# A change to a kernel

A Trainium2 kernel in raw Bass. Each change is traced through the code before it is run; then its result is given, and at the end why.

## The inputs

From the reference program:

~~~python
kernel_name = 'mk_conv_preact_d2_conv_nchw256_f6e5a5'
~~~

The reference program's inputs, by name, type and shape:

~~~text
x: float32 [1, 256, 96, 96]
L0_conv_Wq: float32 [256, 256]
L0_conv_bq: float32 [256]
L0_conv_Wk: float32 [256, 256]
L0_conv_bk: float32 [256]
L0_conv_Wv: float32 [256, 256]
L0_conv_bv: float32 [256]
L1_conv_Wc: float32 [256, 256]
L1_conv_bc: float32 [256]
L1_conv_Woff: float32 [4, 2, 256]
L1_conv_boff: float32 [4, 2]
L1_conv_Wwt: float32 [4, 256]
L1_conv_bwt: float32 [4]
~~~

## The kernel

This version passes the check below. Parts that the changes do not touch are left out, as marked.

~~~python
import itertools
from contextlib import ExitStack
import numpy as np
import concourse.bass as bass
from concourse import mybir
F32 = mybir.dt.float32
BF16 = mybir.dt.bfloat16
F32R = mybir.dt.float32r
U32 = mybir.dt.uint32
ALU = mybir.AluOpType
ACT = mybir.ActivationFunctionType
AX_X = mybir.AxisListType.X
ds = bass.ds
P = 128
C, H, W = 256, 96, 96
HW = H * W
CB = C // P
NT = HW // P
GROUPS = 32
PER_GROUP = C // GROUPS
EPS = 1e-5
HEADS = 4
NFLOW = 3 * HEADS
NPROJ = C + NFLOW
LEVELS = 255.0
ROUND = 1.5 * 2.0 ** 23
CHUNK = 512
NCH = HW // CHUNK
# ... lines 29 to 52 left out
def shape_constants():
# ... lines 54 to 79 left out
    group = np.zeros((P, P), np.float32)
# ... lines 81 to 87 left out
    grid = np.zeros((P, NT, NFLOW), np.float32)
# ... lines 89 to 96 left out
def build(nc, x, WqT, bq, WvT, bv, WpT, bp, out):
# ... lines 98 to 102 left out
    with ExitStack() as ctx:
        def sb(name, shape, dt=F32):
            return ctx.enter_context(nc.sbuf_tensor(name, shape, dt))
        def sem(name):
            return ctx.enter_context(nc.semaphore(name))
        ps = ctx.enter_context(nc.psum_tensor("ps", [P, 8, CHUNK], F32))
        xs = sb("xs", [P, CB, HW])
        ident = sb("ident", [P, P])
        identb = sb("identb", [P, P], BF16)
        group = sb("group", [P, P])
        small = sb("small", [P, 256])
        wp = sb("wp", [P, CB, NPROJ])
        link_sem = sem("link_sem")
        linked = [0]
        def link(eng, ins):
# ... lines 118 to 123 stand in the diff
                col[name] = (sum(w for _, w in col.values()), n)
            a, w = col[name]
            return small[:, a:a + w]
        for nme in ("mean", "var", "rstd", "nmr", "mg", "mn", "sc", "bvp", "mean1", "var1", "rstd1", "nmr1"):
# ... lines 128 to 133 stand in the diff
        with ExitStack() as c0:
            def sb0(name, shape, dt=F32):
                return c0.enter_context(nc.sbuf_tensor(name, shape, dt))
            v = sb0("v", [P, CB, HW])
            pick_mask = sb0("pick_mask", [P, (3 * C + CHUNK) // 2])
# ... lines 139 to 144 left out
            with ExitStack() as c1:
# ... lines 146 to 149 left out
                stats = sb1("stats", [P, CB, NCH, 6])
# ... lines 151 to 188 left out
                cst_ready = sem("cst_ready")
# ... lines 190 to 195 left out
                with nc.Block(no_gpsimd_drain=True) as block:
                    @block.sync
                    def _(sp):
                        n = HW // PIECES
                        for t in range(CB):
                            for i in range(PIECES):
                                sp.dma_start(xs[:, t, i * n:(i + 1) * n], x_c[t][:, i * n:(i + 1) * n]) \
                                    .then_inc(x_landed[t][i], 16)
                                if t == 0 and i == 0:
                                    sp.dma_start(group[:, :], k_["group"]).then_inc(c_landed, 16)
                                    sp.dma_start(ident[:, :], k_["ident"]).then_inc(c_landed, 16)
                        sp.dma_start(wv[:, :, :], WvT.rearrange("(t p) n -> p t n", p=P)).then_inc(w_landed, 16)
                        sp.dma_start(column("bvp"), bv).then_inc(w_landed, 16)
                        sp.dma_start(ana[:, :, :], k_["ana"].bitcast(BF16)).then_inc(ana_landed, 16)
                        sp.dma_start(identb[:, :], k_["identb"].bitcast(BF16)).then_inc(bq_landed, 16)
                        sp.dma_start(wq[:, :, :], WqT.rearrange("(t p) n -> p t n", p=P)).then_inc(bq_landed, 16)
                        sp.dma_start(wp[:, :, :], WpT.rearrange("(t p) n -> p t n", p=P)).then_inc(bq_landed, 16)
                        sp.dma_start(pick, k_["pick"].bitcast(BF16)).then_inc(bq_landed, 16)
                        for r in range(3):
                            sp.dma_start(bq3[r:r + 1, :], bq.rearrange("(a n) -> a n", a=1)).then_inc(bq_landed, 16)
                        sp.dma_start(column("eye3")[0:3, :], k_["ident"][0:3, 0:3]).then_inc(bq_landed, 16)
                        sp.wait_ge(bq_landed, 16 * 8)
                        sp.wait_ge(ana_landed, 16)
                    @block.vector
# ... lines 220 to 225 stand in the diff
                        per = NCH // PIECES
                        for t in range(CB):
                            for i in range(PIECES):
                                dve.wait_ge(x_landed[t][i], 16)
                                for j in range(i * per, (i + 1) * per):
                                    V.bn_stats(stats[:, t, j, :], xs[:, t, j * CHUNK:(j + 1) * CHUNK]).then_inc(stats_done, 1)
                        dve.wait_ge(stats_done, NCH * CB)
                        for t in range(CB):
                            V.bn_aggr(column("mv")[:, 2 * t:2 * t + 2],
                                      stats[:, t, :, :].rearrange("p a b -> p (a b)")).then_inc(mean_in, 1)
                        dve.wait_ge(mean_in, CB)
                        dve.wait_ge(mean_out, 1)
                        mv = column("mv").rearrange("p (t k) -> p k t", k=2)
                        link(dve, V.tensor_copy(column("mg"), ps[:, 7, 0:2]))
                        link(dve, V.tensor_tensor(column("d"), mv[:, 0, :], column("mg"), ALU.subtract))
                        link(dve, V.tensor_tensor(column("mean"), column("d"), column("d"), ALU.mult))
                        V.tensor_tensor(column("e"), column("mean"), mv[:, 1, :], ALU.add).then_inc(var_in, 1)
                        dve.wait_ge(var_out, 1)
                        V.tensor_scalar(column("var"), ps[:, 7, 2:4], EPS, None, ALU.add).then_inc(std_in, 1)
# ... lines 245 to 249 left out
                        for t in range(CB):
                            V.tensor_scalar(wvs[:, t, :], wv[:, t, :], column("rstd")[:, t:t + 1], None,
                                            ALU.mult).then_inc(wvs_ready, 1)
                        dve.wait_ge(norm_ready, 1)
                        dve.wait_ge(bvp_out, 1)
                        V.tensor_tensor(column("bvp"), column("bvp"), ps[:, 7, 4:6], ALU.add).then_inc(bvp_ready, 1)
# ... lines 256 to 276 left out
                        def rounded(n, u):
                            dve.wait_ge(abs_free, n + (CB * NQ + 1))
                            dve.wait_ge(transposed, n + 1)
                            V.tensor_scalar(u_ring[u][:, :], t_ring[u][:, :], -0.5 + 2.0 ** -16, ROUND,
                                            ALU.add, ALU.add).then_inc(u_ready, 1)
                        def q_out(n, u):
                            dve.wait_ge(transposed, n + 3)
                            dve.wait_ge(qt_free, n + 1)
                            V.tensor_scalar(qt_ring[u][:, :, :].rearrange("p a b -> p (a b)"), q_psum(u), -ROUND, None,
                                            ALU.add).then_inc(qt_ready, 1)
# ... lines 287 to 295 left out
                    def _(pool):
                        G = nc.gpsimd
                        done = [0]
                        def chain(ins):
                            done[0] += 1
# ... lines 301 to 307 stand in the diff
                        chain(G.tensor_tensor(bq_rest, bq_rest, bqp[1], ALU.subtract))
                        chain(G.tensor_copy(bqp[2], bq_rest))
                        for i in range(3):
                            o = bq_row if i else bq_sum
                            chain(G.tensor_scalar(o, bqp[i], column("eye3")[0:3, i:i + 1], 0.0, ALU.mult, ALU.add))
# ... lines 313 to 316 left out
                        for t in range(CB):
                            pool.wait_ge(scale_ready, t + 1)
                            with pool.Fori(0, NQ // 2) as j:
                                for u in range(2):
# ... lines 321 to 324 left out
                                    nc.gpsimd.tensor_scalar(t_ring[u][:, :], a_ring[u][:, :], column("less_mn")[:, t:t + 1],
                                                            column("sc")[:, t:t + 1], ALU.add, ALU.mult).then_inc(abs_free, 1)
                    @block.scalar
                    def _(act):
                        S = nc.scalar
                        act.wait_ge(std_in, 1)
                        S.activation(column("std"), column("var"), ACT.Sqrt).then_inc(std_out, 1)
                        def absolute(t, j, u):
                            S.activation(a_ring[u][:, :], xs[:, t, ds(j * (2 * QCH) + u * QCH, QCH)], ACT.Abs,
                                         scale=column("rstd")[:, t:t + 1], bias=column("nmr")[:, t:t + 1]).then_inc(abs_ready, 1)
                        def v_out(n, chunk, ob, slot):
                            act.wait_ge(v_psum, n + 1)
                            S.activation(v[:, ob, ds(chunk * CHUNK, CHUNK)], ps[:, 4 + slot, :], ACT.Identity,
                                         bias=column("bvp")[:, ob:ob + 1]).then_inc(v_free, 1)
# ... lines 339 to 369 left out
                    def _(pe):
                        T = nc.tensor
# ... lines 372 to 398 left out
                        def turn(n, u):
                            pe.wait_ge(u_ready, n + 3)
                            for i in range(QT):
                                m = T.transpose(q_psum(u)[:, i * P:(i + 1) * P], u_ring[u][:, i * P:(i + 1) * P], ident[:, :])
                            m.then_inc(transposed, 1)
                        def v_quarter(n, chunk, i):
                            if i == 0:
                                pe.wait_ge(v_free, n + 2)
                            h, kb = i // 2, i % 2
# ... lines 408 to 411 left out
                        def four_steps(t, j, last=False):
                            for i in range(4):
# ... lines 414 to 419 left out
                                for k in range(QT):
                                    m = T.matmul(coef_psum(t), ana[:, ds(j * (4 * QT) + (i * QT + k), 1), :]
                                                 .rearrange("p a n -> p (a n)"),
                                                 qt_ring[u][:, k, :], start=False, stop=False, skip_group_check=True)
                                m.then_inc(qt_free, 1)
                        def coef_psum(t):
# ... lines 426 to 432 stand in the diff
                            with pe.Fori(0, FOURS - (t == CB - 1)) as j:
                                four_steps(t, j)
# ... lines 435 to 437 left out
            with ExitStack() as c3:
                SLOTS = 3
                stage_all = sb0("stage", [P, SLOTS, 4 * C])
                stage = [[stage_all[:, i, h * 2 * C:(h + 1) * 2 * C].rearrange("p (a c) -> p a c", a=2) for h in range(2)]
# ... lines 442 to 448 stand in the diff
                TPC = CHUNK // P
                LAG = 4
                def chunk_of(n):
                    return n % 3 * ROUNDS + n // 3
                def columns(n):
                    return slice(chunk_of(n) * CHUNK, (chunk_of(n) + 1) * CHUNK)
# ... lines 455 to 476 left out
                s2_ready = sem("s2_ready")
# ... lines 478 to 485 left out
                y_ready = sem("y_ready")
                x1_ready = sem("x1_ready")
                stats1_done = sem("stats1_done")
# ... lines 489 to 494 left out
                STEP_V = [(14, 6), (15, 7), (16, 6), (17, 7)]
                LATE_V = EARLY_V + STEP_V
# ... lines 497 to 503 stand in the diff
                FLOWS = slice(C, C + 2 * HEADS)
                HEADS_COLS = slice(C, NPROJ)
                SKIP = float(2 ** 20)
                PAIRS = NT // 2
                ON_DVE = [[(k, q) for k in range(HEADS) for q in range(n[k])] for n in ((3, 3, 2, 2), (3, 2, 2, 2))]
                ON_PE = [[(k, q) for k in range(HEADS) for q in range(4) if (k, q) not in mine] for mine in ON_DVE]
                ND = [len(mine) for mine in ON_DVE]
                NP = [len(mine) for mine in ON_PE]
                HALF = 5
                TURNS = []
                for t in range(NT + 1):
                    rest = [(t - 1, n) for n in range(HALF, ND[(t - 1) % 2])] if t > 0 else []
                    first = [(t, n) for n in range(HALF)] if t < NT else []
# ... lines 517 to 523 stand in the diff
                GROUP_OF = [g for g, n in enumerate(SIZES) for _ in range(n)]
                UP_FRONT = 3
                FLOWS_AHEAD = 20
                weights = sb3("weights", [P, NT, HEADS, 4])
# ... lines 528 to 534 stand in the diff
                base = sb3("base", [P, MOST, 2 * HEADS])
                off = sb3("off", [P, MOST, 2 * HEADS])
                far = sb3("far", [P, MOST, 2 * HEADS])
                row = sb3("row", [P, MOST, HEADS])
                tent = sb3("tent", [P, 2, MOST, 2 * HEADS])
# ... lines 540 to 573 left out
                sample = [pick_mask[:, 0:CB * 2 * P].rearrange("p (c n) -> p c n", c=CB), sb3("sample1", [P, CB, 2 * P])[:, :, :]]
                grid_landed = sem("grid_landed")
                mean1_in = sem("mean1_in")
# ... lines 577 to 583 stand in the diff
                bias_row_ready = sem("bias_row_ready")
                bias_out = sem("bias_out")
                bias_ready = sem("bias_ready1")
                flow_psum = sem("flow_psum")
                flow_taken = sem("flow_taken")
                off_ready = sem("off_ready")
                index_ready = sem("index_ready")
# ... lines 591 to 608 left out
                def flow_bank(g):
                    return (1, 4, 5)[g] if g < UP_FRONT else 7
# ... lines 611 to 614 left out
                def diags_by(t):
                    return (t // 2) * sum(NP) + sum(NP[:t % 2 + 1])
                with nc.Block(no_gpsimd_drain=True) as block:
# ... lines 618 to 624 stand in the diff
                        sp.dma_start(table[HW:HW + W, C:2 * C], zeros).then_inc(edges_stored, 16)
                        def store(n):
                            u = n % SLOTS
                            for h in range(2):
                                sp.wait_ge(stage_ready, 2 * n + h + 1)
# ... lines 630 to 636 left out
                        for p in range(PAIRS):
                            sp.wait_ge(out_ready, p + 1)
                            sp.dma_start(out_c[:, :, p * 2 * P:(p + 1) * 2 * P], xs[:, :, p * 2 * P:(p + 1) * 2 * P]) \
                                .then_inc(written[p // DONE_PAIRS], 16)
                        for i in range(DONE_GROUPS):
                            sp.wait_ge(written[i], 16 * DONE_PAIRS)
                    @block.gpsimd
                    def _(pool):
                        def synthesis(n):
                            nc.gpsimd.dma_start(syn_ring[n % 2][:, :], k_["syn"][:, columns(n)]).then_inc(syn_landed[n % 2], 16)
                        synthesis(0)
                        synthesis(1)
                        nc.gpsimd.memset(zeros, 0.0).then_inc(zeros_ready, 1)
# ... lines 650 to 655 stand in the diff
                                synthesis(n + 2)
                            if n < LAG:
                                continue
                            pool.wait_ge(y_ready, n - LAG + 1)
                            here = columns(n - LAG)
                            for cb in range(CB):
                                nc.gpsimd.tensor_tensor(xs[:, cb, here], xs[:, cb, here], v[:, cb, here], ALU.add) \
                                    .then_inc(x1_ready, 1)
                        nc.gpsimd.memset(more[:, :, :], 0.0).then_inc(more_filled, 1)
                        for u in range(len(stored)):
                            pool.wait_ge(stored[u], 64 * (NCH // len(stored)))
                        pool.wait_ge(edges_stored, 32)
                        pool.wait_ge(more_filled, 1)
                        for t in range(NT):
                            if t in FIRST:
                                pool.wait_ge(index_ready, GROUP_OF[t] + 1)
# ... lines 672 to 683 left out
                    def _(dve):
# ... lines 685 to 692 left out
                        def square_sums(n):
                            for cb in range(CB):
# ... lines 695 to 697 left out
                                V.tensor_tensor(s2_ring[n % 2][cb][:, :], sq_ring[cb][:, :], ps[:, 2 * cb + 1, :],
                                                ALU.add).then_inc(s2_ready, 1)
# ... lines 700 to 724 left out
                        def product(n):
# ... lines 726 to 729 left out
                            V.scalar_tensor_tensor(v[:, :, columns(n)], ps[:, a:a + 2, :], 1.0, v[:, :, columns(n)],
                                                   ALU.add, ALU.mult).then_inc(y_ready, 1)
                        def stat(n):
                            for cb in range(CB):
                                dve.wait_ge(x1_ready, 2 * n + cb + 1)
                                V.bn_stats(stats[:, cb, n, :], xs[:, cb, columns(n)]).then_inc(stats1_done, 1)
                        square_sums(0)
                        for n in range(NCH):
# ... lines 738 to 746 left out
                            if n >= LAG + 1:
                                stat(n - LAG - 1)
                        maxima(NCH - 1, 1)
                        fold(ROUNDS - 1)
# ... lines 751 to 786 stand in the diff
                            n, t0 = SIZES[g], FIRST[g]
                            r = slice(0, n)
                            dve.wait_ge(flow_psum, t0 + n)
                            both = ps[:, flow_bank(g), 0:n * NFLOW].rearrange("p (t f) -> p t f", f=NFLOW)
# ... lines 791 to 809 stand in the diff
                            logit = pos[:, r, 2 * HEADS:NFLOW]
                            link(dve, V.tensor_reduce(top[:, r], logit, AX_X, ALU.max))
                            V.tensor_tensor(expo[:, r, :], logit, top[:, r, None].broadcast_to([P, n, HEADS]), ALU.subtract) \
                                .then_inc(expo_in, 1)
                        def weigh(g):
                            n, t0 = SIZES[g], FIRST[g]
                            r = slice(0, n)
                            dve.wait_ge(expo_out, g + 1)
                            link(dve, V.tensor_reduce(total[:, r], expo[:, r, :], AX_X, ALU.add))
                            link(dve, V.reciprocal(share[:, r], total[:, r]))
                            link(dve, V.tensor_tensor(expo[:, r, :], expo[:, r, :], share[:, r, None].broadcast_to([P, n, HEADS]),
                                                      ALU.mult))
                            dve.wait_ge(tent_ready, g + 1)
                            for i in range(2):
                                ins = V.tensor_tensor(wy[:, i, r, :], pairs_of(tent[:, i, r, :], 1), expo[:, r, :], ALU.mult)
                            link(dve, ins)
                            for i in range(2):
                                for j in range(2):
                                    ins = V.tensor_tensor(weights[:, t0:t0 + n, :, 2 * i + j], pairs_of(tent[:, i, r, :], 0),
                                                          wy[:, j, r, :], ALU.mult)
# ... lines 830 to 849 stand in the diff
                            if n == 0 or ON_DVE[i][n - 1][0] != k:
                                dve.wait_ge(landed[place_of[t, k]], 16 * use_of[t, k])
# ... lines 852 to 858 left out
                            if n == 0:
                                if p >= 1:
                                    dve.wait_ge(added, added_by(t - 2, ND[i] - 1))
                                V.tensor_scalar(to, corner, weight, None, ALU.mult).then_inc(added, 1)
                            else:
                                dve.wait_ge(added, added_by(t, n - 1))
                                V.scalar_tensor_tensor(to, corner, weight, ps[:, DVE_SUM, i * C:(i + 1) * C],
                                                       ALU.mult, ALU.add).then_inc(added, 1)
# ... lines 867 to 872 left out
                        def result(p):
                            dve.wait_ge(projected, p + 1)
                            here = xs[:, :, p * 2 * P:(p + 1) * 2 * P]
                            V.tensor_tensor(here, ps[:, PROJECT[p % 2], :].rearrange("p (c n) -> p c n", c=CB), here,
                                            ALU.add).then_inc(out_ready, 1)
# ... lines 878 to 900 left out
                    def _(act):
                        S = nc.scalar
                        def v_out(i):
                            chunk, bank = LATE_V[i]
                            act.wait_ge(late_v_psum, i + 1)
                            S.activation(v[:, 1, chunk * CHUNK:(chunk + 1) * CHUNK], ps[:, bank, :], ACT.Identity,
                                         bias=column("bvp")[:, 1:2]).then_inc(late_v_out, 1)
                        def square(n, cb):
                            act.wait_ge(parts_ready, 2 * n + cb + 1)
                            if n >= 1:
                                act.wait_ge(s2_ready, 2 * (n - 1) + cb + 1)
# ... lines 912 to 914 left out
                        def root(n, cb):
                            act.wait_ge(s2_ready, 2 * n + cb + 1)
                            S.activation(s2_ring[n % 2][cb][:, :], s2_ring[n % 2][cb][:, :], ACT.Sqrt).then_inc(root_ready, 1)
# ... lines 918 to 921 left out
                        def leave(n, h):
                            act.wait_ge(x1_turned, 2 * n + h + 1)
                            if h == 0 and n >= SLOTS:
                                act.wait_ge(stored[n % SLOTS], 64 * (n // SLOTS))
                            S.copy(stage[n % SLOTS][h].rearrange("p a c -> p (a c)"), ps[:, 6 + h, :]).then_inc(stage_ready, 1)
# ... lines 927 to 932 left out
                        for n in range(NCH):
# ... lines 934 to 938 left out
                            for h in range(2):
                                if n + 1 < NCH:
                                    root(n + 1, h)
                                if n >= LAG + 1:
# ... lines 943 to 954 stand in the diff
                            if g > 0:
                                act.wait_ge(weights_ready, g)
                            S.activation(tent[:, 0, r, :], off[:, r, :], ACT.Abs).then_inc(dist_ready, 1)
                            S.activation(tent[:, 1, r, :], off[:, r, :], ACT.Abs, bias=column("one")).then_inc(dist_ready, 1)
                            act.wait_ge(expo_in, g + 1)
                            S.activation(expo[:, r, :], expo[:, r, :], ACT.Exp).then_inc(expo_out, 1)
# ... lines 961 to 963 left out
                        def diags(t):
                            if t in FIRST:
                                act.wait_ge(weights_ready, GROUP_OF[t] + 1)
                            if t >= DIAGS:
                                act.wait_ge(combined, t - DIAGS + 1)
                            for n, (k, q) in enumerate(ON_PE[t % 2]):
                                S.activation(diag[t % DIAGS][n], ident[:, :], ACT.Copy, scale=weights[:, t, k, q:q + 1]) \
                                    .then_inc(diag_ready, 1)
                        def diag_sums(t):
                            if t >= DIAGS:
                                act.wait_ge(projected, (t - DIAGS) // 2 + 1)
                            S.activation(diag_sum[t % DIAGS], ident[:, :], ACT.Copy, scale=wsum[:, t:t + 1]).then_inc(sum_ready, 1)
                        def keep(p):
                            act.wait_ge(turned, p + 1)
                            if p >= 2:
                                act.wait_ge(projected, p - 1)
# ... lines 980 to 988 stand in the diff
                                    tents(g)
                            if p + 1 < PAIRS:
                                for t in range(2 * p + 2, 2 * p + 4):
                                    diags(t)
# ... lines 993 to 998 left out
                    def _(pe):
                        T = nc.tensor
                        def v_unit(i):
                            chunk, bank = LATE_V[i]
# ... lines 1003 to 1008 left out
                        def parts(n):
                            pe.wait_ge(syn_landed[n % 2], 16 * (n // 2 + 1))
                            for cb in range(CB):
                                if n >= 1:
                                    pe.wait_ge(s2_ready, 2 * (n - 1) + cb + 1)
# ... lines 1014 to 1028 left out
                        def mask_turn(r):
                            pe.wait_ge(m_ready, r + 1)
                            o = ps[0:SPLITS * BLOCKS, 5, 0:CHUNK // 2].bitcast(BF16)
                            for i in range(TPC):
                                m = T.transpose(o[:, i * P:(i + 1) * P], m_p[:, i, :, :].rearrange("p s b -> p (s b)"), identb[:, :])
# ... lines 1034 to 1040 stand in the diff
                            elif n == 0:
                                pe.wait_ge(late_v_out, len(LATE_V))
                            for cb in range(CB):
                                m = T.matmul(ps[:, spread_banks(n)[cb], :], pick[:, n % 3, cb * P:(cb + 1) * P], mask,
                                             start=True, stop=True)
# ... lines 1046 to 1055 stand in the diff
                                        at = chunk_of(n) * CHUNK + (2 * h + a) * P
                                        m = T.transpose(ps[:, 6 + h, a * C + cb * P:a * C + (cb + 1) * P],
                                                        xs[:, cb, at:at + P], ident[:, :])
                                m.then_inc(x1_turned, 1)
# ... lines 1060 to 1069 left out
                        for n in range(NCH):
# ... lines 1071 to 1079 left out
                            if n >= LAG + 1:
                                turn(n - LAG - 1)
                            if n >= 3 and n % 3 == 0:
# ... lines 1083 to 1092 stand in the diff
                                 start=True, stop=True).then_inc(mean1_out, 1)
                        pe.wait_ge(var1_in, 1)
                        T.matmul(ps[:, 0, 2:4], group[:, :], column("e"), start=True, stop=True).then_inc(var1_out, 1)
                        def flows(t):
                            g = GROUP_OF[t]
                            i = t - FIRST[g]
                            if i == 0 and g >= UP_FRONT:
                                if g == UP_FRONT:
                                    pe.wait_ge(stage_ready, 2 * NCH)
                                else:
                                    pe.wait_ge(flow_taken, g)
                            for kb in range(CB):
# ... lines 1105 to 1126 stand in the diff
                            if t >= 2:
                                pe.wait_ge(joined, t - 1)
                            for n, (k, q) in enumerate(ON_PE[i]):
# ... lines 1130 to 1143 left out
                        def project(p):
# ... lines 1145 to 1148 left out
                            for cb in range(CB):
                                o = ps[:, PROJECT[p % 2], cb * 2 * P:(cb + 1) * 2 * P]
                                for kb in range(CB):
                                    T.matmul(o, wps[:, kb, cb * P:(cb + 1) * P], sample[p % 2][:, kb, :], start=kb == 0, stop=False)
                                for i in range(2):
                                    m = T.matmul(o[:, i * P:(i + 1) * P], bias[:, cb * P:(cb + 1) * P],
# ... lines 1155 to 1161 stand in the diff
                                project(p - 2)
                            combine(2 * p + 1)
                            for t in range(2 * p + FLOWS_AHEAD, min(2 * p + FLOWS_AHEAD + 2, NT)):
                                flows(t)
# ... lines 1166 to 1193 left out
~~~

## The check

Each version is built for the chip and then run in the instruction-level simulator with its race detector on. The run must end, and the outputs must be finite and agree with the reference within bounds. A version can fail by a data race, a semaphore race, a deadlock, NaN or inf, wrong values, a read of memory that it has not written, or a refusal by the build. The simulator fills memory that was never written with NaN and refuses most reads of bytes that still belong to an earlier tile.

## Change 1, to the kernel above

~~~diff
--- before.py
+++ after.py
@@ -118,6 +118,10 @@
             linked[0] += 1
             ins.then_inc(link_sem, 1)
             eng.wait_ge(link_sem, linked[0])
+        def mark(ins):
+            linked[0] += 1
+            ins.then_inc(link_sem, 1)
+            return linked[0]
         col = {}
         def column(name, n=1):
             if name not in col:
@@ -128,6 +132,7 @@
             column(nme, CB)
         for nme in ("d", "e", "std", "mx_", "ptp", "rp", "less_mn"):
             column(nme, CB)
+        column("eps", 1)
         column("mv", 2 * CB)
         column("one", 1)
         column("eye3", 3)
@@ -220,6 +225,7 @@
                     def _(dve):
                         V = nc.vector
                         V.memset(column("one"), 1.0).then_inc(cst_ready, 1)
+                        V.memset(column("eps"), EPS).then_inc(cst_ready, 1)
                         V.memset(ones[:, :], 1.0).then_inc(cst_ready, 1)
                         V.memset(bqs[:, :], 0.0).then_inc(cst_ready, 1)
                         V.memset(mask, 0.0).then_inc(cst_ready, 1)
@@ -301,7 +307,7 @@
                             ins.then_inc(bias_step, 1)
                             pool.wait_ge(bias_step, done[0])
                         pool.wait_ge(bq_landed, 16 * 8)
-                        pool.wait_ge(cst_ready, 4)
+                        pool.wait_ge(cst_ready, 5)
                         chain(G.tensor_copy(bqp[0], bq3[:, :]))
                         chain(G.tensor_tensor(bq_rest, bq3[:, :], bqp[0], ALU.subtract))
                         chain(G.tensor_copy(bqp[1], bq_rest))
@@ -426,7 +432,7 @@
                             return ps[:, 6, t * P:(t + 1) * P]
                         def nothing(t, start):
                             T.matmul(coef_psum(t), mask[:, 0:P], mask[:, 0:P], start=start, stop=not start, skip_group_check=True)
-                        pe.wait_ge(cst_ready, 4)
+                        pe.wait_ge(cst_ready, 5)
                         turn(0, 0)
                         for t in range(CB):
                             nothing(t, True)
@@ -442,7 +448,7 @@
                          for i in range(SLOTS)]
                 stats = sb0("stats1", [P, CB, NCH, 6])
                 ones_row = sb0("ones_row", [P, P])
-                bias_row = sb0("bias_row", [1, NPROJ])
+                bias_row = sb0("bias_row", [P, NPROJ])
                 grid = sb0("grid", [P, NT, NFLOW])
                 zeros = sb0("zeros", [W, C])[:, :]
                 ROUNDS = NCH // 3
@@ -497,7 +503,7 @@
                 def late_v_of(n):
                     return max(0, chunk_of(n) - LATE_V[0][0] + 1)
                 def spread_banks(n):
-                    return (6, 7) if n < NCH - 3 else ((0, 1), (2, 3), (4, 5))[n - (NCH - 3)]
+                    return (6, 7) if n < NCH - LAG else ((0, 1), (2, 3), (4, 5), (0, 1))[n - (NCH - LAG)]
                 def sb3(name, shape, dt=F32):
                     return c3.enter_context(nc.sbuf_tensor(name, shape, dt))
                 QUAD = 4 * C
@@ -517,7 +523,7 @@
                     both = itertools.zip_longest(rest, first)
                     TURNS.append([a for two in both for a in two if a is not None])
                 PLACE = {a: i for i, a in enumerate(itertools.chain(*TURNS))}
-                SIZES = [2, 4, 6] + [12] * 5
+                SIZES = [1, 3, 8] + [12] * 5
                 MOST = max(SIZES)
                 FIRST = [sum(SIZES[:g]) for g in range(len(SIZES))]
                 assert sum(SIZES) == NT
@@ -528,7 +534,8 @@
                 wsum = sb3("wsum", [P, NT])
                 index = sb3("index", [P, NT, HEADS], U32)
                 wps = sb3("wps", [P, CB, NPROJ])
-                nmr_wide = sb3("nmr_wide", [P, CB, P])
+                mg_wide = sb3("mg_wide", [P, CB, P])
+                first_x = sb3("first_x", [P, CB, P])
                 bias = sb3("bias", [P, C])
                 pos = sb3("pos", [P, MOST, NFLOW])
                 low = sb3("low", [P, MOST, 2 * HEADS])
@@ -577,7 +584,8 @@
                 mean1_out = sem("mean1_out")
                 var1_in = sem("var1_in")
                 var1_out = sem("var1_out")
-                std1_in = sem("std1_in")
+                first_ready = sem("first_ready")
+                grid_ready = sem("grid_ready")
                 std1_out = sem("std1_out")
                 wide_ready = sem("wide_ready")
                 wps_ready = sem("wps_ready")
@@ -618,7 +626,7 @@
                     @block.sync
                     def _(sp):
                         sp.dma_start(sel[:, :, :], k_["sel"]).then_inc(sel_landed, 16)
-                        sp.dma_start(bias_row[:, :], bp.rearrange("(a n) -> a n", a=1)).then_inc(grid_landed, 16)
+                        sp.dma_start(bias_row[:, :], bp.rearrange("(a n) -> a n", a=1).broadcast_to([P, NPROJ])).then_inc(grid_landed, 16)
                         sp.dma_start(grid[:, :, :], k_["grid"]).then_inc(grid_landed, 16)
                         sp.wait_ge(zeros_ready, 1)
                         sp.dma_start(table[0:W, 0:C], zeros).then_inc(edges_stored, 16)
@@ -650,6 +658,10 @@
                         pool.wait_ge(grid_landed, 32)
                         nc.gpsimd.tensor_scalar(bias_row[:, FLOWS], bias_row[:, FLOWS], W / (W - 1.0), 0.0, ALU.mult, ALU.add) \
                             .then_inc(bias_row_ready, 1)
+                        pool.wait_ge(bias_row_ready, 1)
+                        nc.gpsimd.tensor_tensor(grid[:, :, :], grid[:, :, :],
+                                                bias_row[:, None, HEADS_COLS].broadcast_to([P, NT, NFLOW]), ALU.add) \
+                            .then_inc(grid_ready, 1)
                         for n in range(NCH + LAG):
                             if n + 2 < NCH:
                                 pool.wait_ge(parts_ready, 2 * n + 2)
@@ -751,36 +763,32 @@
                         for n in range(NCH - LAG, NCH):
                             product(n)
                             stat(n - 1)
-                        stat(NCH - 1)
-                        dve.wait_ge(stats1_done, 2 * NCH)
                         for t in range(CB):
+                            dve.wait_ge(x1_ready, 2 * (NCH - 1) + t + 1)
+                            V.bn_stats(stats[:, t, NCH - 1, :], xs[:, t, columns(NCH - 1)]).then_inc(stats1_done, 1)
+                            dve.wait_ge(stats1_done, 2 * (NCH - 1) + t + 1)
                             V.bn_aggr(column("mv")[:, 2 * t:2 * t + 2], stats[:, t, :, :].rearrange("p a b -> p (a b)")) \
                                 .then_inc(mean1_in, 1)
                         V.memset(ones_row[:, :], 1.0).then_inc(wide_ready, 1)
+                        dve.wait_ge(mean1_in, CB)
                         dve.wait_ge(mean1_out, 1)
-                        dve.wait_ge(mean1_in, CB)
                         mv = column("mv").rearrange("p (t k) -> p k t", k=2)
-                        link(dve, V.tensor_copy(column("mg"), ps[:, 0, 0:2]))
-                        link(dve, V.tensor_tensor(column("d"), mv[:, 0, :], column("mg"), ALU.subtract))
+                        link(dve, V.tensor_tensor(column("d"), mv[:, 0, :], ps[:, 0, 0:2], ALU.subtract))
                         link(dve, V.tensor_tensor(column("mean"), column("d"), column("d"), ALU.mult))
                         V.tensor_tensor(column("e"), column("mean"), mv[:, 1, :], ALU.add).then_inc(var1_in, 1)
-                        dve.wait_ge(var1_out, 1)
-                        V.tensor_scalar(column("var1"), ps[:, 0, 2:4], EPS, None, ALU.add).then_inc(std1_in, 1)
+                        link(dve, V.tensor_scalar(column("mg"), ps[:, 0, 0:2], -1.0, None, ALU.mult))
+                        for t in range(CB):
+                            V.tensor_scalar(first_x[:, t, :], xs[:, t, 0:P], column("mg")[:, t:t + 1], None,
+                                            ALU.add).then_inc(first_ready, 1)
                         dve.wait_ge(std1_out, 1)
-                        link(dve, V.reciprocal(column("rstd1"), column("mean1")))
-                        for t in range(CB):
-                            V.tensor_scalar(wps[:, t, HEADS_COLS], wp[:, t, HEADS_COLS], column("rstd1")[:, t:t + 1], None,
-                                            ALU.mult).then_inc(wps_ready, 1)
-                        link(dve, V.scalar_tensor_tensor(column("nmr1"), column("mg"), -1.0, column("rstd1"), ALU.mult, ALU.mult))
+                        link(dve, V.reciprocal(column("rstd1"), column("std")))
+                        V.tensor_tensor(wps[:, :, HEADS_COLS], wp[:, :, HEADS_COLS],
+                                        column("rstd1")[:, :, None].broadcast_to([P, CB, NFLOW]), ALU.mult).then_inc(wps_ready, 1)
                         dve.wait_ge(wide_ready, 1)
                         for t in range(CB):
-                            V.tensor_scalar(nmr_wide[:, t, :], ones_row[:, :], column("nmr1")[:, t:t + 1], None,
+                            V.tensor_scalar(mg_wide[:, t, :], ones_row[:, :], column("mg")[:, t:t + 1], None,
                                             ALU.mult).then_inc(wide_ready, 1)
-                        dve.wait_ge(grid_landed, 32)
-                        dve.wait_ge(bias_out, 1)
-                        few = SIZES[0]
-                        to_all = ps[:, 2, None, HEADS_COLS]
-                        link(dve, V.tensor_tensor(grid[:, 0:few, :], to_all.broadcast_to([P, few, NFLOW]), grid[:, 0:few, :], ALU.add))
+                        dve.wait_ge(grid_ready, 1)
                         def pairs_of(a, i):
                             return a.rearrange("p t (k c) -> p t k c", c=2)[:, :, :, i]
                         def locate(g):
@@ -791,19 +799,22 @@
                             V.tensor_tensor(pos[:, r, :], both, grid[:, t0:t0 + n, :], ALU.add).then_inc(flow_taken, 1)
                             dve.wait_ge(flow_taken, g + 1)
                             at = pos[:, r, 0:2 * HEADS]
-                            link(dve, V.tensor_scalar(low[:, r, :], at, -0.5, 0.0, ALU.add, ALU.max))
-                            link(dve, V.tensor_scalar(base[:, r, :], low[:, r, :], W - 2.0, ROUND, ALU.min, ALU.add))
+                            below = mark(V.tensor_scalar(low[:, r, :], at, -0.5, 0.0, ALU.add, ALU.max))
+                            beyond = mark(V.tensor_scalar(far[:, r, :], at, float(W), None, ALU.is_gt))
+                            dve.wait_ge(link_sem, below)
+                            rounded = mark(V.tensor_scalar(base[:, r, :], low[:, r, :], W - 2.0, ROUND, ALU.min, ALU.add))
+                            dve.wait_ge(link_sem, beyond)
+                            outside = mark(V.scalar_tensor_tensor(far[:, r, :], at, -1.0, far[:, r, :], ALU.is_lt, ALU.add))
+                            dve.wait_ge(link_sem, rounded)
                             link(dve, V.tensor_scalar(low[:, r, :], base[:, r, :], 1.0, -ROUND, ALU.mult, ALU.add))
+                            link(dve, V.scalar_tensor_tensor(row[:, r, :], pairs_of(low[:, r, :], 1), float(W),
+                                                             pairs_of(low[:, r, :], 0), ALU.mult, ALU.add))
+                            dve.wait_ge(link_sem, outside)
+                            link(dve, V.scalar_tensor_tensor(row[:, r, :], pairs_of(far[:, r, :], 0), SKIP, row[:, r, :],
+                                                             ALU.mult, ALU.add))
+                            V.scalar_tensor_tensor(index[:, t0:t0 + n, :], pairs_of(far[:, r, :], 1), SKIP, row[:, r, :],
+                                                   ALU.mult, ALU.add).then_inc(index_ready, 1)
                             V.tensor_tensor(off[:, r, :], low[:, r, :], at, ALU.subtract).then_inc(off_ready, 1)
-                            V.scalar_tensor_tensor(row[:, r, :], pairs_of(low[:, r, :], 1), float(W), pairs_of(low[:, r, :], 0),
-                                                   ALU.mult, ALU.add)
-                            dve.wait_ge(off_ready, g + 1)
-                            link(dve, V.scalar_tensor_tensor(far[:, r, :], off[:, r, :], 1.0, off[:, r, :], ALU.add, ALU.mult))
-                            link(dve, V.tensor_scalar(far[:, r, :], far[:, r, :], 2.0, SKIP, ALU.is_gt, ALU.mult))
-                            link(dve, V.scalar_tensor_tensor(row[:, r, :], pairs_of(far[:, r, :], 0), float(W), row[:, r, :],
-                                                             ALU.add, ALU.add))
-                            V.tensor_tensor(index[:, t0:t0 + n, :], row[:, r, :], pairs_of(far[:, r, :], 1),
-                                            ALU.add).then_inc(index_ready, 1)
                         def soften(g):
                             n = SIZES[g]
                             r = slice(0, n)
@@ -830,20 +841,27 @@
                             link(dve, ins)
                             V.tensor_reduce(wsum[:, t0:t0 + n], weights[:, t0:t0 + n, :, :].rearrange("p t k q -> p t (k q)"),
                                             AX_X, ALU.add).then_inc(weights_ready, 1)
+                        to_all = ps[:, 2, None, HEADS_COLS]
+                        def shift(a, b):
+                            return V.tensor_tensor(grid[:, a:b, :], to_all.broadcast_to([P, b - a, NFLOW]), grid[:, a:b, :], ALU.add)
+                        up_front = FIRST[UP_FRONT]
                         locate(0)
                         soften(0)
-                        rest = NT - few
-                        V.tensor_tensor(grid[:, few:NT, :], to_all.broadcast_to([P, rest, NFLOW]), grid[:, few:NT, :], ALU.add)
+                        dve.wait_ge(bias_out, 1)
+                        link(dve, shift(SIZES[0], up_front))
                         weigh(0)
+                        locate(1)
+                        soften(1)
                         for t in range(CB):
                             V.tensor_scalar(wps[:, t, 0:C], wp[:, t, 0:C], column("rstd1")[:, t:t + 1], None,
                                             ALU.mult).then_inc(wps_ready, 1)
+                        weigh(1)
                         dve.wait_ge(bias_out, 2)
                         V.tensor_copy(bias[:, :], ps[:, 3, 0:C]).then_inc(bias_ready, 1)
-                        for g in range(1, UP_FRONT):
-                            locate(g)
-                            soften(g)
-                            weigh(g)
+                        link(dve, shift(up_front, NT))
+                        locate(2)
+                        soften(2)
+                        weigh(2)
                         def add(t, n):
                             p, i = t // 2, t % 2
                             k, q = ON_DVE[i][n]
@@ -943,12 +961,14 @@
                                     leave(n - LAG - 1, h)
                             if n < len(STEP_V):
                                 v_out(len(EARLY_V) + n)
+                        for h in range(2):
+                            leave(NCH - LAG - 1, h)
                         mask_out(ROUNDS - 1)
-                        for n in range(NCH - LAG - 1, NCH):
+                        for n in range(NCH - LAG, NCH):
                             for h in range(2):
                                 leave(n, h)
-                        act.wait_ge(std1_in, 1)
-                        S.activation(column("mean1"), column("var1"), ACT.Sqrt).then_inc(std1_out, 1)
+                        act.wait_ge(var1_out, 1)
+                        S.activation(column("std"), ps[:, 0, 2:4], ACT.Sqrt, bias=column("eps")).then_inc(std1_out, 1)
                         def tents(g):
                             r = slice(0, SIZES[g])
                             act.wait_ge(off_ready, g + 1)
@@ -980,9 +1000,8 @@
                             S.copy(sample[p % 2].rearrange("p c n -> p (c n)"), ps[:, TURNED[p % 2], :]).then_inc(sample_ready, 1)
                         for g in range(UP_FRONT):
                             tents(g)
-                            if g == 0:
-                                for t in range(2):
-                                    diags(t)
+                            if g < 2:
+                                diags(g)
                         for p in range(PAIRS + 1):
                             for g in range(UP_FRONT, len(SIZES)):
                                 if max(FIRST[g] // 2 - 4, 0) == p:
@@ -1034,7 +1053,11 @@
                             m.then_inc(m_turned, 1)
                         def spread(n):
                             pe.wait_ge(mask_ready, n // 3 + 1)
-                            if 2 <= n < NCH - 3:
+                            if n >= NCH - LAG:
+                                pe.wait_ge(s2_ready, 2 * NCH)
+                                if n == NCH - 1:
+                                    pe.wait_ge(y_ready, NCH - LAG + 1)
+                            elif n >= 2:
                                 pe.wait_ge(stage_ready, 2 * (n - 2) + 2)
                             elif n == 1:
                                 pe.wait_ge(y_ready, 1)
@@ -1046,10 +1069,10 @@
                             m.then_inc(mask_psum, 1)
                         def turn(n):
                             pe.wait_ge(x1_ready, 2 * n + 2)
-                            if n + 1 < NCH - 3:
+                            if n + 1 < NCH - LAG:
                                 pe.wait_ge(y_ready, n + 2)
                             for h in range(2):
-                                if n >= NCH - 4:
+                                if n >= NCH - LAG - 1:
                                     pe.wait_ge(stage_ready, 2 * (n - 1) + h + 1)
                                 for a in range(2):
                                     for cb in range(CB):
@@ -1083,10 +1106,11 @@
                                 pe.wait_ge(mask_ready, n // 3)
                             queries(n, 1)
                         spread(NCH - LAG)
+                        turn(NCH - LAG - 1)
                         mask_turn(ROUNDS - 1)
                         for n in range(NCH - LAG + 1, NCH):
                             spread(n)
-                        for n in range(NCH - LAG - 1, NCH):
+                        for n in range(NCH - LAG, NCH):
                             turn(n)
                         pe.wait_ge(mean1_in, CB)
                         T.matmul(ps[:, 0, 0:2], group[:, :], column("mv").rearrange("p (t k) -> p k t", k=2)[:, 0, :],
@@ -1105,22 +1129,28 @@
                                 m = T.matmul(ps[:, flow_bank(g), i * NFLOW:(i + 1) * NFLOW], xs[:, kb, t * P:(t + 1) * P],
                                              wps[:, kb, C:NPROJ], start=kb == 0, stop=kb == CB - 1)
                             m.then_inc(flow_psum, 1)
-                        pe.wait_ge(wps_ready, CB)
-                        pe.wait_ge(x1_ready, 2 * NCH)
-                        for t in range(SIZES[0]):
-                            flows(t)
-                        def broadcast_bias(cols, bank):
+                        def broadcast_bias(cols, bank, row):
                             o = ps[:, bank, cols]
                             for kb in range(CB):
-                                T.matmul(o, nmr_wide[:, kb, :], wp[:, kb, cols], start=kb == 0, stop=False)
-                            T.matmul(o, ones_row[0:1, :], bias_row[:, cols], start=False, stop=True).then_inc(bias_out, 1)
+                                m = T.matmul(o, mg_wide[:, kb, :], wps[:, kb, cols], start=kb == 0, stop=kb == CB - 1 and not row)
+                            if row:
+                                m = T.matmul(o, ones_row[0:1, :], bias_row[0:1, cols], start=False, stop=True)
+                            m.then_inc(bias_out, 1)
+                        pe.wait_ge(first_ready, CB)
+                        pe.wait_ge(wps_ready, 1)
+                        for kb in range(CB):
+                            m = T.matmul(ps[:, flow_bank(0), 0:NFLOW], first_x[:, kb, :], wps[:, kb, HEADS_COLS], start=kb == 0,
+                                         stop=kb == CB - 1)
+                        m.then_inc(flow_psum, 1)
                         pe.wait_ge(wide_ready, 1 + CB)
-                        pe.wait_ge(bias_row_ready, 1)
-                        broadcast_bias(HEADS_COLS, 2)
-                        for t in range(SIZES[0], FLOWS_AHEAD):
+                        broadcast_bias(HEADS_COLS, 2, False)
+                        pe.wait_ge(x1_ready, 2 * NCH)
+                        for t in range(1, FLOWS_AHEAD):
                             flows(t)
                             if t == FIRST[1] + SIZES[1] - 1:
-                                broadcast_bias(slice(0, C), 3)
+                                pe.wait_ge(wps_ready, 1 + CB)
+                                pe.wait_ge(bias_row_ready, 1)
+                                broadcast_bias(slice(0, C), 3, True)
                         def combine(t):
                             i = t % 2
                             pe.wait_ge(diag_ready, diags_by(t))
@@ -1155,7 +1185,7 @@
                                                  diag_sum[(2 * p + i) % DIAGS], start=False, stop=i == 1)
                             m.then_inc(projected, 1)
                         pe.wait_ge(bias_ready, 1)
-                        pe.wait_ge(wps_ready, 2 * CB)
+                        pe.wait_ge(wps_ready, 1 + CB)
                         for p in range(PAIRS):
                             combine(2 * p)
                             if p >= 2:
~~~

### Trace

1. The hunks, in order.
- `mark` adds an increment on `link_sem` without a wait. A column `eps` is added, and `cst_ready` goes 4 to 5 in setter and waiters.
- `bias_row` becomes [P, NPROJ] and is filled by a broadcasting DMA. Pool adds it to `grid` (`grid_ready`).
- `spread_banks` puts n=14 in (0,1) and n=17 in (0,1). `spread`, `turn` and `leave` are reordered.
- SIZES becomes [1,3,8,...]. `mg_wide` replaces `nmr_wide`, and `first_x` is new.
- The last statistics, `mg`, `var`, `std` and `wps` are reordered over PSUM bank 0.
- `locate` is rewritten: `far`, `row`, `index`.
- `grid` is shifted in parts; `diags(g)` runs for g<2.
- PE takes tile 0 from `first_x`, and `broadcast_bias` runs on banks 2 and 3.

2. Constants. Do the five `cst_ready` increments match? Vector issues memsets for one, eps, ones, bqs and mask: five. Pool and PE wait for 5. `eps` is written in the first block and read by ACT in the second. Closed.

3. Bias row and grid. Pool waits `grid_landed` 32, both DMAs. It scales FLOWS, waits `bias_row_ready` 1, then adds [P,NT,NFLOW] in SBUF, which is legal for GpSimd. Vector waits `grid_ready` 1 before `locate(0)`. PE reads `bias_row[0:1]` after `bias_row_ready` 1. The source step of zero in this DMA from DRAM is allowed. Closed by those waits.

4. The spread banks, with NCH=18 and LAG=4. `spread(14)` writes banks 0 and 1 after `s2_ready` 36, so all 36 square sums have finished with those banks. `spread(15)` uses 2,3, `spread(16)` uses 4,5, and `spread(17)` returns to 0,1 after `y_ready` 15, which is `product(14)`. Closed.

5. The early turn. `turn(13)` waits `x1_ready` 28, which implies `y_ready` 14, so `product(13)` has left banks 6,7. It also waits `stage_ready` 25 and 26, the leaves of chunk 12. ACT then runs `leave(13,h)` before `mask_out(5)`, and PE runs `turn(13)` before `mask_turn(5)`: the same order, so no cycle. `turn(14)` waits 27 and 28; `turn(17)` waits 33 and 34. Closed.

6. Last statistics. For t=0 Vector waits `x1_ready` 35, issues `bn_stats`, and waits `stats1_done` 35; for t=1 it waits 36 and 36. `bn_aggr` then has every chunk. PE waits `mean1_in` 2 and writes `ps[:, 0, 0:2]`. `product(17)`, the last reader of bank 0, precedes this through `y_ready` and `x1_ready`. Closed.

7. Bank 0 after the mean. Vector waits `mean1_out` 1 and computes `d` from `ps[:, 0, 0:2]`, one PSUM input, legal. Then `mean`, then `e` with `.then_inc(var1_in, 1)`. Next it issues `V.tensor_scalar(column("mg"), ps[:, 0, 0:2], -1.0, None, ALU.mult)`.
PE does `pe.wait_ge(var1_in, 1)` and then `T.matmul(ps[:, 0, 2:4], group...)`. Is the `mg` read ordered with that write? `var1_in` is raised by `e`, issued before `mg`, so it covers only the `d` read. Nothing PE waits for comes from `mg`. In the other direction `mg` waits only on link counts, not on `var1_out`.
The columns are disjoint (0:2 against 2:4), but both lie in bank 0 over all four quadrants. The Trainium skill's PSUM page says that a TensorE write and a VectorE access to one bank and quadrant at once raise a collision even at disjoint columns, and that the guard has to be by bank. The old code copied `mg` before `d`, hence before `var1_in`. The conflict stands open.

8. ACT on the same bank. ACT waits `var1_out` 1 and reads `ps[:, 0, 2:4]`. That follows the PE write, but nothing orders it with the `mg` read either. A second pair on bank 0, reads on both sides, which the same page also counts as a collision.

9. `first_x`, `wps`, `mg_wide`. `first_x` follows link(mg) and `first_ready` reaches 2. The head part of `wps` makes `wps_ready` 1, and the two projection halves make it 3 = 1+CB, which PE awaits before the bank 3 broadcast. `mg_wide` raises `wide_ready` to 3. Tile 0 uses centred x and needs no shift; tiles 1 to 11 and 12 on get the shift from bank 2 after `bias_out` 1. PE reaches the `wps_ready` 3 wait at t=3, after issuing flows 1 to 3, which `locate(1)` needs (`flow_psum` 4). No cycle.

10. `locate`. Do partial waits on `link_sem` hold? below=n+1, beyond=n+2, rounded=n+3, outside=n+4 all come from Vector, whose queue is strict FIFO, and each consumer waits for the count of its producer. `link` waits for later counts. `off` is rewritten only after `weigh(g-1)` saw `tent_ready`. Closed for races.

11. `index` values. Old: `row` = low_y·96 + low_x, then `(far + float(W)) + row`, so 96 was added. New: low_y·96 + low_x plus far·SKIP terms, no 96. For low_y=10, low_x=5: old 1061, new 965. The zero stores `table[0:W, 0:C]` and `table[HW:HW+W, C:2*C]` say that the first half of table row r holds pixel r−96 and the second pixel r. The old 1061 gives pixels 965 and 1061; the new 965 gives 869 and 965, one image row too high. The gather lines are left out, but the diff does not alter them. Finite wrong samples follow. The thresholds at>96 and at<−1 match the old test.

12. ACT diags. `diags(1)` waits `weights_ready` 2, after `tents(1)`. `weigh(1)` needs only `tents(1)`. No hang.

13. Weighing. Space grows by `first_x`, 1 KiB, small. Two faults stand: the unordered Vector read of bank 0 against the PE write of the variance, and the index short by 96. The values are compared only when the run has ended, while the race detector works during it and the bank access comes before any `index`. The forecast is a PSUM bank conflict first; if the detector lets disjoint columns pass, wrong values follow.

Verdict before the run: it fails with a data race (chance of passing: 5 in 100).

### Result

The version failed with a data race.

~~~text
PsumBankConflict: PSUM bank conflict (core 0): PE WRITE(ps) and the earlier DVE READ(ps) both use PSUM bank 0, partitions 0-31, and nothing orders them: the earlier instruction is DVE instruction #351 and engine PE is only synchronized with DVE instructions through #350.
Prior Instruction I-3421 : DVE TensorScalarPtr out=[dt.float32@small_set+8:[[256, 128], [1, 2]]] in=[dt.float32@ps_set:[[4096, 128], [1, 2]], -1] op0=AluOpType.mult reverse0=False op1=AluOpType.bypass reverse1=False apply_transpose=False is_tensor_scalar_addr=False is_scalar_tensor_tensor=False is_tensor_tensor_scan=False negate_second_output=False  update:S[link_sem]++1
Current Instruction I-7676 :  PE Matmult wait:S[var1_in]>=1 out=[dt.float32@ps_set+2:[[4096, 128], [1, 2]]] in=[dt.float32@small_set+26:[[256, 128], [1, 2]], dt.float32@group_set:[[128, 128], [1, 128]]] start_tensor_calc=True stop_tensor_calc=True tile_size=(128, 128) tile_position=(0, 0)  update:S[var1_out]++1
~~~

## Trying a fix

Step 7: DVE #351 is the `mg` read; `var1_in`, raised by `e`, covers #350. Moving `mg` before `e` also closes step 8. The same slip follows `bias_ready` if PE writes bank 2 behind it: the bank 2 `shift` moves before it. Step 11's missing `W` is added to `row`.

~~~diff
--- before.py
+++ after.py
@@ -776,6 +776,6 @@
                         link(dve, V.tensor_tensor(column("d"), mv[:, 0, :], ps[:, 0, 0:2], ALU.subtract))
                         link(dve, V.tensor_tensor(column("mean"), column("d"), column("d"), ALU.mult))
+                        link(dve, V.tensor_scalar(column("mg"), ps[:, 0, 0:2], -1.0, None, ALU.mult))
                         V.tensor_tensor(column("e"), column("mean"), mv[:, 1, :], ALU.add).then_inc(var1_in, 1)
-                        link(dve, V.tensor_scalar(column("mg"), ps[:, 0, 0:2], -1.0, None, ALU.mult))
                         for t in range(CB):
                             V.tensor_scalar(first_x[:, t, :], xs[:, t, 0:P], column("mg")[:, t:t + 1], None,
@@ -810,4 +810,5 @@
                             link(dve, V.scalar_tensor_tensor(row[:, r, :], pairs_of(low[:, r, :], 1), float(W),
                                                              pairs_of(low[:, r, :], 0), ALU.mult, ALU.add))
+                            link(dve, V.tensor_scalar(row[:, r, :], row[:, r, :], float(W), None, ALU.add))
                             dve.wait_ge(link_sem, outside)
                             link(dve, V.scalar_tensor_tensor(row[:, r, :], pairs_of(far[:, r, :], 0), SKIP, row[:, r, :],
@@ -858,6 +859,6 @@
                         weigh(1)
                         dve.wait_ge(bias_out, 2)
+                        link(dve, shift(up_front, NT))
                         V.tensor_copy(bias[:, :], ps[:, 3, 0:C]).then_inc(bias_ready, 1)
-                        link(dve, shift(up_front, NT))
                         locate(2)
                         soften(2)
~~~

`var1_in` now follows both bank 0 reads, and `bias_ready` follows the last `shift` read of bank 2. The added `link` restores 96 in `index` and takes its count from `linked`, so later waits stay matched. No wait is added between engines and no space is used. What remains is a fault that the first stop hid, perhaps in the left-out bank assignments or in the reordered turns. Chance of passing: 77 in 100.

The patched version passed the check.

The run confirms that the patched order passes the simulator; the patched version was not run on a chip. The patch cures the fault and gives up the overlap of the `mg` read with the variance matmul. Putting the variance in another bank, if one is free at that point, would be another mend. "The same slip follows `bias_ready`" guesses at left-out lines: whether PE writes bank 2 behind it is not printed. Neither that swap nor the added `W` was tested alone.

## Why change 1 failed

The deciding rule is the one step 7 takes from the Trainium skill's PSUM page: access is ordered by bank and quadrant, not by address. The passing kernel had copied `mg` out of PSUM before `d`, and each of these was linked before `e`, so `var1_in` covered that read. The page measured errors and wrong reads for a TensorE write against a VectorE read, so a chip could report an error and read a wrong `mg` whenever the two overlap; this kernel was not run on one.

The trace in hindsight. The forecast before the first run was right, and step 7 decided it. One phrase there is false: "Nothing PE waits for comes from `mg`". `first_ready` and `wide_ready` both follow from it, but PE awaits them after the variance matmul, so the finding holds.

Step 8's ACT read against the `mg` read is a sound second pair, not run; the patched version orders it too, through `var1_in` and `var1_out`. Step 11's missing 96 is not shown by the failing run, which stopped earlier. The patched version restores it, but no run tested the index alone. Step 11 rested on gather lines left out, and inferred the table layout from the zero stores.

To carry over. When a PSUM read is moved behind the instruction whose semaphore releases another engine's PSUM access, check whether that access touches the same bank and 32-partition quadrant, even at other columns.
